# A change to a kernel

A Trainium2 kernel in Tile for eight cores. Each change is traced through the code before it is run; then its result is given, and at the end why.

## The inputs

From the reference program:

~~~python
kernel_name = 'mk_seq_preln_d1_jaxref_r8_8f780b'
~~~

The reference program's inputs, by name, type and shape, before any split over the cores:

~~~text
L0_attn_x: bfloat16 [4, 1024, 128]
L0_attn_ln_w: bfloat16 [128]
L0_attn_ln_b: bfloat16 [128]
L0_attn_wq: bfloat16 [16, 128, 8]
L0_attn_wk: bfloat16 [16, 128, 8]
L0_attn_wv: bfloat16 [16, 128, 8]
L0_attn_wo: bfloat16 [128, 128]
L0_ffn_rw: bfloat16 [8, 128]
L0_ffn_rb: bfloat16 [8]
L0_ffn_w1: bfloat16 [8, 128, 512]
L0_ffn_b1: bfloat16 [8, 512]
L0_ffn_w2: bfloat16 [8, 512, 128]
L0_ffn_b2: bfloat16 [8, 128]
L0_ffn_sw1: bfloat16 [128, 512]
L0_ffn_sb1: bfloat16 [512]
L0_ffn_sw2: bfloat16 [512, 128]
L0_ffn_sb2: bfloat16 [128]
~~~

## The kernel

This version passes the check below. Lines that stand in the diff are not repeated here, as marked.

~~~python
from concourse import mybir, bass
F32 = mybir.dt.float32
BF = mybir.dt.bfloat16
H16 = mybir.dt.float16
U32 = mybir.dt.uint32
I32 = mybir.dt.int32
ACT = mybir.ActivationFunctionType
ALU = mybir.AluOpType
AX = mybir.AxisListType
ET = mybir.EngineType
EPS = 1e-5
CAP = 512.0
SC = 1.0 / (8.0 ** 0.5)
SLO, SHI = 1e-30, 1e30
PAY = 68
def input_shard_spec():
    return {"L0_attn_x": (("core_a", "core_b"), None, None)}
def kernel(tc, ins, outs):
    nc = tc.nc
    pid = nc.partition_id()
    par = pid % 2
    V, G, PE, S = nc.vector, nc.gpsimd, nc.tensor, nc.scalar
    with tc.tile_pool(name="sb", bufs=1) as sb, \
            tc.tile_pool(name="wk", bufs=2) as wk, \
            tc.tile_pool(name="pp", bufs=4) as ppool, \
            tc.tile_pool(name="ps", bufs=1, space=bass.MemoryType.PSUM) as ps:
        xd = ins["L0_attn_x"]
        x_k = sb.tile([128, 8, 128], BF, name="x_k")
        x_o = sb.tile([128, 4, 128], BF, name="x_o")
        x_rows = xd[0]
        x_par = x_rows.rearrange("(t p two) d -> two p t d", two=2, p=128)
        x_blk = x_rows.rearrange("(k p) d -> p k d", p=128)
        nc.sync.dma_start(out=x_k[:, 0:2], in_=x_blk[:, 0:2])
# ... lines 34 to 46 stand in the diff
        nc.sync.dma_start(out=wo_raw[:], in_=ins["L0_attn_wo"][:])
        rw_raw = sb.tile([8, 128], BF, name="rw_raw")
        nc.sync.dma_start(out=rw_raw[:], in_=ins["L0_ffn_rw"][:])
        rb_bc = sb.tile([128, 8], BF, name="rb_bc")
        nc.sync.dma_start(out=rb_bc[:], in_=ins["L0_ffn_rb"][:].rearrange("(o e) -> o e", o=1).broadcast_to([128, 8]))
        w1r = sb.tile([128, 9, 512], BF, name="w1r")
        w1l = sb.tile([128, 9, 512], BF, name="w1l")
        b1r = sb.tile([9, 512], BF, name="b1r")
        w2r = sb.tile([128, 9, 4, 128], BF, name="w2r")
        b2bc = sb.tile([128, 9, 128], BF, name="b2bc")
        nc.sync.dma_start(out=w1r[:, 0:8, :], in_=ins["L0_ffn_w1"][:].rearrange("e d f -> d e f"))
        nc.sync.dma_start(out=w1l[:, 0:8, :], in_=ins["L0_ffn_w1"][:, 127:128, :].rearrange("e o f -> o e f").broadcast_to([128, 8, 512]))
        nc.sync.dma_start(out=w1r[:, 8, :], in_=ins["L0_ffn_sw1"][:])
        nc.sync.dma_start(out=w1l[:, 8, :], in_=ins["L0_ffn_sw1"][127:128, :].broadcast_to([128, 512]))
        nc.sync.dma_start(out=b1r[0:8, :], in_=ins["L0_ffn_b1"][:])
        nc.sync.dma_start(out=b1r[8:9, :], in_=ins["L0_ffn_sb1"][:].rearrange("(o f) -> o f", o=1))
        nc.sync.dma_start(out=w2r[:, 0:8], in_=ins["L0_ffn_w2"][:].rearrange("e (p c) d -> p e c d", c=4))
        nc.sync.dma_start(out=w2r[:, 8], in_=ins["L0_ffn_sw2"][:].rearrange("(p c) d -> p c d", c=4))
        nc.sync.dma_start(out=b2bc[:, 0:8], in_=ins["L0_ffn_b2"][:].rearrange("(o e) f -> o e f", o=1).broadcast_to([128, 8, 128]))
        nc.sync.dma_start(out=b2bc[:, 8], in_=ins["L0_ffn_sb2"][:].rearrange("(o f) -> o f", o=1).broadcast_to([128, 128]))
        mhalf = sb.tile([128, 4], F32, name="mhalf")
        jmp = sb.tile([128, 128], F32, name="jmp")
        bi = sb.tile([128, 16], F32, name="bi")
        mi = sb.tile([128, 64], F32, name="mi")
        iota8 = sb.tile([128, 8], F32, name="iota8")
        id16 = sb.tile([128, 128], H16, name="id16")
        bml = sb.tile([128, 16], F32, name="bml")
        bm = sb.tile([128, 16], H16, name="bm")
# ... lines 75 to 110 stand in the diff
            V.tensor_single_scalar(m127[:, 0:1], jmp[:, 0:1], -126.5, op=ALU.is_ge)
            V.tensor_single_scalar(id32[:], jmp[:], 0.0, op=ALU.is_equal)
        def consts_f():
# ... lines 114 to 119 stand in the diff
        QBD = sb.tile([128, 4, 16, 128], H16, name="QBD")
        zx = sb.tile([128, 4, 128], F32, name="zx")
        x1 = sb.tile([128, 4, 128], F32, name="x1")
        uT = sb.tile([128, 512], H16, name="uT")
        mine = sb.tile([128, PAY], BF, name="mine")
        rwT = sb.tile([128, 8], F32, name="rwT")
        w1c = sb.tile([128, 9, 4, 128], H16, name="w1c")
        prepd = {}
        def prep_lnA(t):
            st = wk.tile([128, 2, 6], F32, name="st")
            mv = wk.tile([128, 2, 2], F32, name="mv")
            for i in range(2):
                V.bn_stats(st[:, i, :], x_k[:, 2 * t + i, :])
            for i in range(2):
                V.bn_aggr(mv[:, i, :], st[:, i, :])
            pw = wk.tile([128, 2], F32, name="pw")
            V.tensor_scalar(pw[:], mv[:, :, 1], 1.0 + EPS, EPS * EPS, ALU.mult, ALU.add)
            rs = wk.tile([128, 2], F32, name="rs")
            G.tensor_tensor(rs[:], pw[:], mhalf[:, 0:2], ALU.pow)
            prepd[t] = (mv, rs)
        def prep_lnB(t):
            mv, rs = prepd[t]
            yn = wk.tile([128, 2, 128], H16, name="yn")
            for i in range(2):
                V.tensor_scalar(yn[:, i], x_k[:, 2 * t + i, :], mv[:, i, 0:1], rs[:, i:i + 1], ALU.subtract, ALU.mult)
            prepd[t] = yn
        def prep_tr(t):
            yn = prepd[t]
            tp = ps.tile([128, 2, 128], H16, name="tp", tag="misc")
            for i in range(2):
                PE.transpose(tp[:, i, :], yn[:, i], id16[:])
            yT = wk.tile([128, 2, 128], H16, name="yT")
            V.tensor_scalar(yT[:], tp[:], ln_wb[:, 0:1], ln_wb[:, 1:2], ALU.mult, ALU.add)
# ... lines 153 to 165 stand in the diff
            qts[t] = QT
        qts = {}
        def qbd(t, h0, h1):
            V.tensor_tensor(QBD[:, t, h0:h1, :], qts[t][:].unsqueeze(1).broadcast_to([128, h1 - h0, 128]), BM[:, h0:h1, :], ALU.mult)
        def prep_v(t):
            yT = prepd[t]
# ... lines 172 to 178 stand in the diff
            for i in range(4):
                V.bn_stats(st[:, i, :], x_o[:, i, :])
            for i in range(4):
                V.bn_aggr(mv[:, i, :], st[:, i, :])
            pw = wk.tile([128, 4], F32, name="pw4")
            V.tensor_scalar(pw[:], mv[:, :, 1], EPS, None, ALU.add)
            rs = wk.tile([128, 4], F32, name="rs4")
            G.tensor_tensor(rs[:], pw[:], mhalf[:], ALU.pow)
            own["mv"], own["rs"] = mv, rs
        own = {}
        def own_z(t):
            mv, rs = own["mv"], own["rs"]
            zt = wk.tile([128, 128], F32, name="zt")
# ... lines 192 to 201 stand in the diff
            G.tensor_tensor(w1c[:, e], w1r[:, e, :].rearrange("p (f c) -> p c f", c=4),
                            w1l[:, e, :].rearrange("p (f c) -> p c f", c=4), ALU.subtract)
            if e == 0:
                G.tensor_copy(b1h[:], b1r[:].rearrange("e (f c) -> e c f", c=4))
            if e == 8:
                nc.sync.dma_start(out=w1c[127:128].rearrange("p e c f -> p e (c f)"), in_=b1h[:].rearrange("e c f -> e (c f)"))
        units = []
        for t in range(4):
            units.append((t, 2 * t, 0, False))
            units.append((t, 2 * t, 1, False))
            units.append((t, 2 * t + 1, 0, True))
            for kb in range(2 * t):
                units.append((t, kb, 0, False))
                units.append((t, kb, 1, False))
# ... lines 216 to 221 stand in the diff
                    o = sc[:, b_, :].rearrange("p (h q) -> p h q", q=64)
                else:
# ... lines 224 to 245 stand in the diff
            t, kb, hg, half = u
            if "a" not in acc:
                acc["a"] = ps.tile([128, 2, 16, 16], F32, name="acc", tag="acc")
            a = acc["a"]
            if t not in acc:
                acc[t] = True
                PE.matmul(a[:, t % 2].rearrange("p a b -> p (a b)"), lhsT=zz[:, 0:128], rhs=zz[:, 0:256], start=True, stop=False, skip_group_check=True)
            if half:
                for h in range(16):
                    PE.matmul(a[:, t % 2, h, 0:9], lhsT=p[:, h, :], rhs=VA[:, kb, h, 0:9], start=False, stop=False, skip_group_check=True)
            else:
                for k in range(8):
                    h = 8 * hg + k
                    PE.matmul(a[:, t % 2, h, 0:9], lhsT=p[:, k * 128:(k + 1) * 128], rhs=VA[:, kb, h, 0:9], start=False, stop=False, skip_group_check=True)
# ... lines 260 to 280 stand in the diff
            at = pd[t]
            atp = ps.tile([128, 128], H16, name="atp", tag="misc")
            PE.transpose(atp[:], at[:].rearrange("p h e -> p (h e)"), id16[:])
            aT = wk.tile([128, 128], H16, name="aT")
            V.tensor_copy(aT[:], atp[:])
            pd[t] = aT
        def post2(t):
            aT = pd[t]
            op = ps.tile([128, 128], F32, name="op", tag="misc")
            PE.matmul(op[:], lhsT=aT[:], rhs=wo_raw[:], start=True, stop=True)
            V.tensor_tensor(x1[:, t, :], op[:], zx[:, t, :], ALU.add)
            st = wk.tile([128, 6], F32, name="st2")
            V.bn_stats(st[:], x1[:, t, :])
            mv = wk.tile([128, 2], F32, name="mv2")
            V.bn_aggr(mv[:], st[:])
            ve = wk.tile([128, 1], F32, name="ve")
            V.tensor_scalar(ve[:], mv[:, 1:2], EPS, None, ALU.add)
            rs = wk.tile([128, 1], F32, name="rs2")
            G.tensor_tensor(rs[:], ve[:], mhalf[:, 0:1], ALU.pow)
            pd[t] = (mv, rs)
        def post2b(t):
            mv, rs = pd[t]
            u = wk.tile([128, 128], F32, name="u")
            V.tensor_scalar(u[:], x1[:, t, :], mv[:, 0:1], rs[:], ALU.subtract, ALU.mult)
            pd[t] = u
        def post3(t):
            u = pd[t]
            up = ps.tile([128, 128], F32, name="up", tag="misc")
            PE.transpose(up[:], u[:], id32[:])
            u32 = wk.tile([128, 128], F32, name="u32")
            V.tensor_copy(u32[:], up[:])
            V.tensor_scalar(uT[:, t * 128:(t + 1) * 128], u32[:], m127[:, 0:1], m127[:, 1:2], ALU.mult, ALU.add)
            pd[t] = u32
        def post4(t):
            u32 = pd[t]
            lg = ps.tile([128, 8], F32, name="lg", tag="misc")
            PE.matmul(lg[:], lhsT=u32[:], rhs=rwT[:], start=True, stop=True)
            lgs = wk.tile([128, 8], F32, name="lgs")
            V.tensor_tensor(lgs[:], lg[:], rb_bc[:], ALU.add)
            mx = wk.tile([128, 8], F32, name="mx")
            V.max(mx[:], lgs[:])
            ix = wk.tile([128, 8], U32, name="ix")
# ... lines 323 to 355 stand in the diff
            at_iter(2, rw_prep)
            at_iter(2, own_ln)
            at_iter(3, own_z, 0)
            at_iter(3, prep_lnB, 2)
            at_iter(4, prep_tr, 2)
            at_iter(4, post0, 0)
            at_iter(5, prep_qk, 2)
            at_iter(6, post1, 0)
# ... lines 364 to 369 stand in the diff
            at_iter(10, post3, 0)
            at_iter(11, post4, 0)
            at_iter(10, own_z, 1)
            at_iter(11, prep_lnA, 3)
            at_iter(12, prep_lnB, 3)
            at_iter(12, guard, 0)
            at_iter(11, post0, 1)
            at_iter(12, post1, 1)
            at_iter(13, post2, 1)
            at_iter(14, post2b, 1)
            at_iter(14, prep_tr, 3)
            at_iter(15, post3, 1)
            at_iter(16, prep_qk, 3)
            at_iter(17, qbd, 3, 0, 8)
            at_iter(18, qbd, 3, 8, 16)
            at_iter(18, prep_v, 3)
            at_iter(17, post4, 1)
            at_iter(19, guard, 1)
            at_iter(18, own_z, 2)
            at_iter(22, post0, 2)
            at_iter(23, post1, 2)
            at_iter(24, post2, 2)
            at_iter(25, post2b, 2)
            at_iter(26, post3, 2)
            at_iter(27, post4, 2)
            at_iter(28, guard, 2)
            at_iter(27, own_z, 3)
            at_iter(29, consts_f)
            for e, n in enumerate((4, 5, 9, 14, 16, 17, 19, 20, 22)):
                at_iter(n, w1_prep, e)
            N = len(units)
            prev = None
            for n, u in enumerate(units):
                p = expo(u, scs.pop(n))
                if n + 2 < N:
# ... lines 405 to 414 stand in the diff
            hsd = {}
            def ffn_hA(e, cps=(0, 1)):
                if e not in hsd:
                    hsd[e] = wk.tile([128, 4, 384], BF, name="hs", bufs=3)
                hs = hsd[e]
                for cp in cps:
                    sc = ps.tile([128, 2, 512], F32, name="sc", tag="sc", bufs=3)
                    for c in range(2):
# ... lines 423 to 529 stand in the diff
                for k in range(ne):
                    for c in range(4):
                        PE.matmul(sc[:, k, c * 128:(c + 1) * 128], lhsT=w1c[:, e + k, c, :], rhs=uT[:, 384:512], start=True, stop=True)
# ... lines 533 to 601 stand in the diff
~~~

## The check

Each version is built for the chip and then run in the instruction-level simulator with its race detector on. The run must end, and the outputs must be finite and agree with the reference within bounds. A version can fail by a data race, a semaphore race, a deadlock, NaN or inf, wrong values, a read of memory that it has not written, or a refusal by the build. The simulator fills memory that was never written with NaN and refuses most reads of bytes that still belong to an earlier tile. Tile gives a tile its slot at its first write; tiles of one tag take their slots in the order in which the code first writes them, while other ready work may be reordered; a deadlock over slots is found when the kernel is built.

## Change 1, to the kernel above

~~~diff
--- before.py
+++ after.py
@@ -34,13 +34,12 @@
         lnwb = sb.tile([128, 2], BF, name="lnwb")
         nc.scalar.dma_start(out=lnwb[:, 0:1], in_=ins["L0_attn_ln_w"][:].rearrange("(p o) -> p o", o=1))
         nc.scalar.dma_start(out=lnwb[:, 1:2], in_=ins["L0_attn_ln_b"][:].rearrange("(p o) -> p o", o=1))
+        nc.scalar.dma_start(out=x_k[:, 2:4], in_=x_blk[:, 2:4])
         wraw = {}
-        for nm, eng in (("q", nc.sync), ("k", nc.scalar), ("v", nc.sync)):
+        for nm, eng in (("q", nc.sync), ("k", nc.sync), ("v", nc.sync)):
             w = sb.tile([128, 16, 8], BF, name="wraw_" + nm)
             eng.dma_start(out=w[:], in_=ins["L0_attn_w" + nm][:].rearrange("h d e -> d h e"))
             wraw[nm] = w[:].rearrange("p h e -> p (h e)")
-            if nm == "k":
-                nc.sync.dma_start(out=x_k[:, 2:4], in_=x_blk[:, 2:4])
         nc.sync.dma_start(out=x_k[:, 4:8], in_=x_blk[:, 4:8])
         nc.sync.dma_start(out=x_o[:], in_=x_par[bass.ds(par, 1)].rearrange("o p t d -> p (o t) d"))
         wo_raw = sb.tile([128, 128], BF, name="wo_raw")
@@ -75,36 +74,39 @@
         BM = sb.tile([128, 16, 128], H16, name="BM")
         ln_wb = sb.tile([128, 2], F32, name="ln_wb")
         cm2 = sb.tile([128, 2, 64], BF, name="cm2")
-        cmask = sb.tile([128, 64], BF, name="cmask")
-        zz = sb.tile([128, 264], BF, name="zz")
+        zz = sb.tile([128, 512], BF, name="zz")
         VA = sb.tile([128, 8, 16, 10], H16, name="VA")
         pz = [sb.tile([128, 16, 128], BF, name="pz%d" % i) for i in range(2)]
         m127 = sb.tile([128, 2], F32, name="m127")
         id32 = sb.tile([128, 128], F32, name="id32")
         strict_m1 = sb.tile([128, 128], BF, name="strict_m1")
         incl_m1 = sb.tile([128, 128], BF, name="incl_m1")
+        avg = sb.tile([128, 128], BF, name="avg")
         onesb = sb.tile([128, 128], BF, name="onesb")
         smask = sb.tile([128, 8, 16], BF, name="smask")
+        idb = sb.tile([128, 128], BF, name="idb")
+        ngm = sb.tile([128, 64], BF, name="ngm")
         def consts_a():
             G.iota(bi[:], pattern=[[-8, 16]], base=0, channel_multiplier=1, allow_small_or_imprecise_dtypes=True)
             G.iota(jmp[:], pattern=[[1, 128]], base=0, channel_multiplier=-1, allow_small_or_imprecise_dtypes=True)
             G.iota(mi[:], pattern=[[2, 64]], base=0, channel_multiplier=-1, allow_small_or_imprecise_dtypes=True)
             G.iota(iota8[:], pattern=[[1, 8]], base=0, channel_multiplier=0, allow_small_or_imprecise_dtypes=True)
+            V.memset(zz[:], 0.0)
             V.memset(mhalf[:], -0.5)
             V.memset(VA[:, :, :, 8:9], 1.0)
-            V.memset(pz[0][:, :, 0:64], 0.0)
             V.tensor_single_scalar(bml[:], bi[:], 7.0, op=ALU.is_le)
             V.scalar_tensor_tensor(bm[:], bi[:], 0.0, bml[:], ALU.is_ge, ALU.mult)
+            V.tensor_single_scalar(id16[:], jmp[:], 0.0, op=ALU.is_equal)
             V.tensor_copy(BM[:, 0:8], bm[:, 0:8].unsqueeze(2).broadcast_to([128, 8, 128]))
-        def consts_b():
-            V.tensor_single_scalar(id16[:], jmp[:], 0.0, op=ALU.is_equal)
+            V.tensor_scalar(cm2[:, 0, :], mi[:], 0.0, -1e30, ALU.is_lt, ALU.mult)
+            V.tensor_scalar(cm2[:, 1, :], mi[:], -1.0, -1e30, ALU.is_lt, ALU.mult)
         def consts_c():
             V.tensor_copy(BM[:, 8:16], bm[:, 8:16].unsqueeze(2).broadcast_to([128, 8, 128]))
+            V.tensor_copy(ngm[:], cm2[:, bass.ds(par, 1), :].rearrange("p o f -> p (o f)"))
+            V.tensor_copy(idb[:], id16[:])
         def consts_d():
-            V.tensor_single_scalar(cm2[:, 0, :], mi[:], 0.0, op=ALU.is_ge)
-            V.tensor_single_scalar(cm2[:, 1, :], mi[:], -1.0, op=ALU.is_ge)
-            V.tensor_copy(cmask[:], cm2[:, bass.ds(par, 1), :].rearrange("p o f -> p (o f)"))
-            V.memset(zz[:], 0.0)
+            V.memset(pz[0][:, :, 0:64], 0.0)
+        def consts_d2():
             V.memset(pz[1][:, :, 0:64], 0.0)
         def consts_e():
             V.tensor_single_scalar(m127[:, 1:2], jmp[:, 0:1], -126.5, op=ALU.is_le)
@@ -114,6 +116,7 @@
             G.tensor_scalar(strict_m1[:], jmp[:], 0.0, 1.0, ALU.is_gt, ALU.subtract)
             G.tensor_scalar(incl_m1[:], jmp[:], 0.0, 1.0, ALU.is_ge, ALU.subtract)
             G.memset(onesb[:], 1.0)
+            G.memset(avg[:], 1.0 / 128.0)
             G.memset(smask[:], 1.0)
             G.memset(smask[:, :, 0:1], 0.0)
         KT = sb.tile([128, 1024], H16, name="KT")
@@ -153,13 +156,13 @@
             prepd[t] = yT
         def prep_qk(t):
             yT = prepd[t]
-            kq = ps.tile([128, 2, 256], F32, name="kq", tag="acc" if t == 0 else "misc")
+            kq = ps.tile([128, 2, 256], F32, name="kq", tag="misc")
             yf = yT[:].rearrange("p a b -> p (a b)")
             PE.matmul(kq[:, 0, :], lhsT=wraw["q"], rhs=yf, start=True, stop=True)
             PE.matmul(kq[:, 1, :], lhsT=wraw["k"], rhs=yf, start=True, stop=True)
             QT = wk.tile([128, 128], H16, name="QT")
             V.tensor_copy(QT[:], kq[:, 0, :].rearrange("p (i two) -> p two i", two=2)[:, bass.ds(par, 1), :].rearrange("p o i -> p (o i)"))
-            if t == 0:
+            if t <= 1:
                 S.copy(KT[:, t * 256:(t + 1) * 256], kq[:, 1, :])
             else:
                 V.tensor_copy(KT[:, t * 256:(t + 1) * 256], kq[:, 1, :])
@@ -172,7 +175,7 @@
             vp = ps.tile([128, 2, 128], F32, name="vp", tag="acc" if t == 0 else "misc")
             for j in range(2):
                 PE.matmul(vp[:, j, :], lhsT=yT[:, j, :], rhs=wraw["v"], start=True, stop=True)
-            V.tensor_copy(VA[:, 2 * t:2 * t + 2, :, 0:8], vp[:].rearrange("p j (h e) -> p j h e", e=8))
+            (S.copy if t == 0 else V.tensor_copy)(VA[:, 2 * t:2 * t + 2, :, 0:8], vp[:].rearrange("p j (h e) -> p j h e", e=8))
         def own_ln():
             st = wk.tile([128, 4, 6], F32, name="st4")
             mv = wk.tile([128, 4, 2], F32, name="mv4")
@@ -192,10 +195,8 @@
             G.tensor_scalar(zt[:], x_o[:, t, :], mv[:, t, 0:1], rs[:, t:t + 1], ALU.subtract, ALU.mult)
             G.tensor_tensor(zx[:, t, :], zt[:], x_o[:, t, :], ALU.add)
         def rw_prep():
-            idb = sb.tile([8, 8], BF, name="idb")
-            V.tensor_copy(idb[:], id16[0:8, 0:8])
             rp = ps.tile([128, 8], BF, name="rp", tag="misc")
-            PE.transpose(rp[:], rw_raw[:], idb[:])
+            PE.transpose(rp[:], rw_raw[:], idb[0:8, 0:8])
             V.tensor_copy(rwT[:], rp[:])
         b1h = sb.tile([9, 4, 128], H16, name="b1h")
         def w1_prep(e):
@@ -216,6 +217,7 @@
         def scores(u):
             t, kb, hg, half = u
             sc = ps.tile([128, 2, 512], F32, name="sc", tag="sc", bufs=3)
+            diag = kb >= 2 * t
             for b_ in range(2):
                 if half:
                     rhs = QBD[:, t, 8 * b_:8 * b_ + 8, 64:128]
@@ -224,22 +226,20 @@
                     h0 = 8 * hg + 4 * b_
                     rhs = QBD[:, t, h0:h0 + 4, :]
                     o = sc[:, b_, :].rearrange("p (h q) -> p h q", q=128)
-                PE.matmul(o, lhsT=KT[:, kb * 128:(kb + 1) * 128], rhs=rhs, start=True, stop=True)
+                PE.matmul(o, lhsT=KT[:, kb * 128:(kb + 1) * 128], rhs=rhs, start=True, stop=not diag)
+            if diag:
+                n = 8 if half else 4
+                for b_ in range(2):
+                    o = sc[:, b_, :].rearrange("p (h q) -> p h q", h=n)[:, :, 0:64]
+                    PE.matmul(o, lhsT=idb[:], rhs=ngm[:].unsqueeze(1).broadcast_to([128, n, 64]), start=False, stop=True, skip_group_check=True)
             return sc
         def expo(u, sc):
             t, kb, hg, half = u
+            if half:
+                S.activation(pz[t % 2][:, :, 64:128], sc[:].rearrange("p a (h q) -> p (a h) q", q=64), ACT.Exp, scale=SC)
+                return pz[t % 2]
             p = ppool.tile([128, 1024], BF, name="p")
             S.activation(p[:], sc[:].rearrange("p a b -> p (a b)"), ACT.Exp, scale=SC)
-            return p
-        def mask(u, p):
-            t, kb, hg, half = u
-            if half:
-                V.tensor_tensor(pz[t % 2][:, :, 64:128], p[:].rearrange("p (h q) -> p h q", q=64),
-                                cmask[:].unsqueeze(1).broadcast_to([128, 16, 64]), ALU.mult)
-                return pz[t % 2]
-            pv = p[:].rearrange("p (h q) -> p h q", q=128)
-            if kb == 2 * t:
-                V.tensor_tensor(pv[:, :, 0:64], pv[:, :, 0:64], cmask[:].unsqueeze(1).broadcast_to([128, 8, 64]), ALU.mult)
             return p
         acc = {}
         def av(u, p):
@@ -260,21 +260,25 @@
         pd = {}
         def post0(t):
             a = acc["a"]
-            aS = wk.tile([128, 16, 9], F32, name="aS")
-            V.tensor_copy(aS[:], a[:, t % 2, :, 0:9])
             rec = wk.tile([128, 16], F32, name="rec")
-            V.reciprocal(rec[:], aS[:, :, 8])
             at = wk.tile([128, 16, 8], H16, name="at")
-            V.tensor_tensor(at[:], aS[:, :, 0:8], rec[:].unsqueeze(2).broadcast_to([128, 16, 8]), ALU.mult)
+            if t < 3:
+                aS = wk.tile([128, 16, 9], F32, name="aS")
+                V.tensor_copy(aS[:], a[:, t % 2, :, 0:9])
+                src = aS
+            else:
+                src = a[:, t % 2]
+            V.reciprocal(rec[:], src[:, :, 8])
+            V.tensor_tensor(at[:], src[:, :, 0:8], rec[:].unsqueeze(2).broadcast_to([128, 16, 8]), ALU.mult)
             pd[t] = at
-            aSd[t] = aS
+            aSd[t] = rec
         aSd = {}
         def guard(t):
-            aS = aSd[t]
+            rec = aSd[t]
             okl = wk.tile([128, 16], F32, name="okl")
-            V.tensor_single_scalar(okl[:], aS[:, :, 8], SLO, op=ALU.is_ge)
+            V.tensor_single_scalar(okl[:], rec[:], SLO, op=ALU.is_ge)
             ok = wk.tile([128, 16], F32, name="ok")
-            V.scalar_tensor_tensor(ok[:], aS[:, :, 8], SHI, okl[:], ALU.is_le, ALU.mult)
+            V.scalar_tensor_tensor(ok[:], rec[:], SHI, okl[:], ALU.is_le, ALU.mult)
             with nc.allow_low_precision("counts up to 16 are exact in bf16"):
                 V.tensor_reduce(mine[:, 64 + t:65 + t], ok[:], AX.X, ALU.add)
         def post1(t):
@@ -323,33 +327,38 @@
             V.max_index(ix[:], mx[:], lgs[:])
             ixf = wk.tile([128, 2], F32, name="ixf")
             V.tensor_copy(ixf[:], ix[:, 0:2])
-            V.tensor_tensor(mine[:, 16 * t:16 * t + 16].rearrange("p (s e) -> p s e", s=2), iota8[:].unsqueeze(1).broadcast_to([128, 2, 8]),
+            V.tensor_tensor(mine[:, 0:64].rearrange("p (s t e) -> p s t e", s=2, t=4)[:, :, t, :], iota8[:].unsqueeze(1).broadcast_to([128, 2, 8]),
                             ixf[:].unsqueeze(2).broadcast_to([128, 2, 8]), ALU.is_equal)
         with tc.manual_schedule():
             consts_a()
+            wps = ps.tile([128, 512], F32, name="wps", tag="acc")
+            def warm(k, n=512):
+                for _ in range(k):
+                    PE.matmul(wps[:, 0:n], lhsT=zz[:, 0:128], rhs=zz[:, 0:n], start=True, stop=True)
+            warm(9)
             prep_lnA(0)
-            consts_b()
             V.tensor_copy(ln_wb[:], lnwb[:])
+            prep_lnA(1)
             prep_lnB(0)
             prep_tr(0)
+            warm(1)
+            prep_lnB(1)
             prep_qk(0)
             qbd(0, 0, 4)
             qbd(0, 4, 8)
             scs = {0: scores(units[0])}
-            prep_lnA(1)
+            prep_tr(1)
+            prep_v(0)
             consts_c()
             qbd(0, 8, 16)
             scs[1] = scores(units[1])
-            prep_v(0)
-            prep_lnB(1)
-            prep_tr(1)
-            consts_d()
             first = {t: min(i for i, u in enumerate(units) if u[0] == t) for t in range(4)}
             side = {}
             def at_iter(n, f, *a):
                 side.setdefault(n, []).append((f, a))
             at_iter(0, prep_qk, 1)
             at_iter(0, qbd, 1, 0, 8)
+            at_iter(0, consts_d)
             at_iter(1, prep_v, 1)
             at_iter(1, qbd, 1, 8, 16)
             at_iter(2, prep_lnA, 2)
@@ -364,6 +373,7 @@
             at_iter(6, qbd, 2, 0, 8)
             at_iter(7, prep_v, 2)
             at_iter(7, consts_e)
+            at_iter(3, consts_d2)
             at_iter(8, post2, 0)
             at_iter(9, post2b, 0)
             at_iter(7, qbd, 2, 8, 16)
@@ -405,10 +415,9 @@
                     scs[n + 2] = scores(units[n + 2])
                 for f, a in side.get(n, []):
                     f(*a)
-                pm = mask(u, p)
                 if prev is not None:
                     av(*prev)
-                prev = (u, pm)
+                prev = (u, p)
             av(*prev)
             M = sb.tile([128, 4, 9], F32, name="M")
             ysb = {}
@@ -423,107 +432,114 @@
                         PE.matmul(sc[:, c, 0:384], lhsT=w1c[:, e, 2 * cp + c, :], rhs=uT[:, 0:384], start=True, stop=True)
                     S.activation(hs[:, 2 * cp:2 * cp + 2, :], sc[:, :, 0:384], ACT.Gelu)
             yps = {}
-            def ymm(e):
+            def ymm(e, bias=False):
                 hs = hsd.pop(e)
                 y = ps.tile([128, 3, 128], F32, name="y", tag="acc")
+                if bias:
+                    PE.matmul(y[:], lhsT=avg[:], rhs=b2bc[:, e].unsqueeze(1).broadcast_to([128, 3, 128]), start=True, stop=False, skip_group_check=True)
                 for k in range(3):
                     for c in range(4):
-                        PE.matmul(y[:, k, :], lhsT=hs[:, c, k * 128:(k + 1) * 128], rhs=w2r[:, e, c, :], start=(c == 0), stop=(c == 3))
+                        PE.matmul(y[:, k, :], lhsT=hs[:, c, k * 128:(k + 1) * 128], rhs=w2r[:, e, c, :], start=(c == 0 and not bias), stop=(c == 3), skip_group_check=bias)
                 yps[e] = y
             def yev(e):
-                yy = sb.tile([128, 3, 128], F32, name="ysb%d" % e)
+                yy = sb.tile([128, 3, 128], BF, name="ysb%d" % e)
                 V.tensor_tensor(yy[:], yps.pop(e)[:], b2bc[:, e].unsqueeze(1).broadcast_to([128, 3, 128]), ALU.add)
                 ysb[e] = yy
-            def comb(e, t):
-                V.scalar_tensor_tensor(x1[:, t, :], ysb[e][:, t, :], M[:, t, e:e + 1], x1[:, t, :], ALU.mult, ALU.add)
+            ys = {}
+            def prod(e, split):
+                src = ysb[e] if e in ysb else yps.pop(e)
+                pr = wk.tile([128, 3, 128], BF, name="pr", bufs=4)
+                mb = M[:, :, e:e + 1]
+                if split:
+                    V.tensor_tensor(pr[:, 0:2], src[:, 0:2], mb[:, 0:2].broadcast_to([128, 2, 128]), ALU.mult)
+                    G.tensor_tensor(pr[:, 2], src[:, 2], mb[:, 2].broadcast_to([128, 128]), ALU.mult)
+                else:
+                    V.tensor_tensor(pr[:], src[:], mb[:, 0:3].broadcast_to([128, 3, 128]), ALU.mult)
+                return pr
+            def psum_add(e, pr):
+                if "s" not in ys:
+                    ys["s"] = ps.tile([128, 4, 128], F32, name="ysum", tag="misc")
+                PE.matmul(ys["s"][:, 0:3], lhsT=idb[:], rhs=pr[:], start=(e == 0), stop=(e == 8), skip_group_check=True)
             every = sb.tile([128, 8, PAY], BF, name="every")
             def exchange():
                 with tc.collective(replica_groups=[list(range(8))], shared_outs=[every[:]], sems=1) as cc:
                     (recv,) = cc.sems
                     inc = cc.remote_dma_broadcast_einops(every[:], mine[:], remote_sem=recv, repeat="R p f -> S p R f")
                     cc.wait_inc(recv, inc, acquire=[every[:]])
-            ev5 = every[:, :, 0:64].rearrange("p r (t s e) -> p r t s e", t=4, s=2)
-            E1 = ev5[:, :, :, 0, :]
-            E2 = ev5[:, :, :, 1, :]
+            evh = every[:].rearrange("p (b h) f -> p b h f", h=2)
+            def Eh(k, h):
+                return evh[:, :, h, 32 * k:32 * k + 32]
+            E1 = every[:, :, 0:32]
+            E2 = every[:, :, 32:64]
             rt = {}
-            def prefix(Ebh, key):
+            def te(x):
+                return x.rearrange("p b (t e) -> p b t e", e=8)
+            def prefix_a(A0, A1, key):
                 s1 = wk.tile([128, 8, 16], BF, name="s1")
-                s1v = s1[:].rearrange("p e (b t) -> p b t e", t=4)
-                for b_ in range(4):
-                    V.tensor_tensor(s1v[:, b_], Ebh[:, b_, 0], Ebh[:, b_, 1], ALU.add)
+                V.tensor_tensor(s1[:].rearrange("p e (b t) -> p b t e", t=4), te(A0), te(A1), ALU.add)
                 inc_ = wk.tile([128, 8, 16], BF, name="inc_")
                 V.tensor_tensor_scan(inc_[:].rearrange("p e b -> p (e b)"), smask[:].rearrange("p e b -> p (e b)"),
                                      s1[:].rearrange("p e b -> p (e b)"), 0.0, ALU.mult, ALU.add)
+                rt["s" + key] = (A0, A1, s1, inc_)
+            def prefix_b(key, total):
+                A0, A1, s1, inc_ = rt["s" + key]
+                P = ps.tile([128, 33, 8], F32, name="P" + key, tag="misc")
+                Pv = P[:, 0:32, :].rearrange("p (b h t) e -> p h b t e", b=4, h=2)
+                s1v = s1[:].rearrange("p e (b t) -> p b t e", t=4)
                 incv = inc_[:].rearrange("p e (b t) -> p b t e", t=4)
-                P = ps.tile([128, 33, 8], F32, name="P" + key, tag="misc")
-                Pv = P[:, 0:32, :].rearrange("p (b h t) e -> p b h t e", b=4, h=2)
-                PE.matmul(P[:].rearrange("p a e -> p (a e)"), lhsT=zz[:, 0:128], rhs=zz[:], start=True, stop=False, skip_group_check=True)
-                def mm(out, lhsT, rhs):
-                    PE.matmul(out, lhsT=lhsT, rhs=rhs, start=False, stop=False, skip_group_check=True)
-                for b_ in range(4):
-                    mm(Pv[:, b_, 0], strict_m1[:], s1v[:, b_])
-                    mm(Pv[:, b_, 1], strict_m1[:], Ebh[:, b_, 1])
-                    mm(Pv[:, b_, 1], incl_m1[:], Ebh[:, b_, 0])
-                    mm(Pv[:, b_, 0], onesb[:], incv[:, b_])
-                    mm(Pv[:, b_, 1], onesb[:], incv[:, b_])
-                mm(P[:, 32, :], onesb[:], inc_[:, :, 15])
+                def mm(out, lhsT, rhs, st):
+                    PE.matmul(out, lhsT=lhsT, rhs=rhs, start=st, stop=False, skip_group_check=True)
+                mm(Pv[:, 0], strict_m1[:], s1v, True)
+                mm(Pv[:, 1], strict_m1[:], te(A1), True)
+                mm(Pv[:, 1], incl_m1[:], te(A0), False)
+                mm(Pv[:, 0], onesb[:], incv, False)
+                mm(Pv[:, 1], onesb[:], incv, False)
+                if total:
+                    mm(P[:, 32, :], onesb[:], inc_[:, :, 15], True)
                 rt["P" + key] = P
-            def bh(x):
-                return x.rearrange("p (b h) t e -> p b h t e", h=2)
-            def route1a():
-                prefix(bh(E1), "1")
             def route1b():
                 P1 = rt["P1"]
-                tmp = wk.tile([128, 8, 4, 8], F32, name="tmp")
-                V.tensor_tensor(tmp[:], P1[:, 0:32, :].rearrange("p (r t) e -> p r t e", t=4), E1, ALU.mult)
-                posp = wk.tile([128, 32], F32, name="posp")
-                V.tensor_reduce(posp[:], tmp[:].rearrange("p r t e -> p (r t) e"), AX.X, ALU.add)
-                ovf = sb.tile([128, 32], F32, name="ovf")
-                V.tensor_single_scalar(ovf[:], posp[:], CAP, op=ALU.is_ge)
+                ovE = wk.tile([128, 8, 32], BF, name="ovE")
+                V.scalar_tensor_tensor(ovE[:], P1[:, 0:32, :].rearrange("p (r t) e -> p r (t e)", t=4), CAP, E1, ALU.is_ge, ALU.mult)
+                ovf = sb.tile([128, 32], BF, name="ovf")
+                with nc.allow_low_precision("sums of one-hots"):
+                    V.tensor_reduce(ovf[:], ovE[:].rearrange("p r (t e) -> p (r t) e", e=8), AX.X, ALU.add)
+                E2m = sb.tile([128, 8, 32], BF, name="E2m")
+                V.tensor_tensor(te(E2m[:]), te(E2), ovf[:].rearrange("p (r t) -> p r t", t=4).unsqueeze(3).broadcast_to([128, 8, 4, 8]), ALU.mult)
+                E2h = E2m[:].rearrange("p (b h) f -> p b h f", h=2)
+                prefix_a(E2h[:, :, 0], E2h[:, :, 1], "2")
                 used = sb.tile([128, 8], F32, name="used")
                 V.tensor_single_scalar(used[:], P1[:, 32, :], CAP, op=ALU.min)
-                E2m = sb.tile([128, 32, 8], BF, name="E2m")
-                V.tensor_tensor(E2m[:].rearrange("p (r t) e -> p r t e", t=4), E2,
-                                ovf[:].rearrange("p (r t) -> p r t", t=4).unsqueeze(3).broadcast_to([128, 8, 4, 8]), ALU.mult)
-                rt.update(ovf=ovf, used=used, E2m=E2m)
-            def route2a():
-                prefix(rt["E2m"][:].rearrange("p (b h t) e -> p b h t e", b=4, h=2), "2")
+                kp = sb.tile([128, 4, 8], F32, name="kp")
+                V.tensor_tensor(kp[:].rearrange("p t e -> p (t e)"), E1[:, bass.ds(pid, 1)].rearrange("p o f -> p (o f)"),
+                                ovE[:, bass.ds(pid, 1)].rearrange("p o f -> p (o f)"), ALU.subtract)
+                rt.update(ovf=ovf, used=used, E2m=E2m, kp=kp)
             def route2b():
-                ovf, used, E2m = rt["ovf"], rt["used"], rt["E2m"]
-                P2 = rt["P2"]
+                ovf, used, E2m, kp, P2 = rt["ovf"], rt["used"], rt["E2m"], rt["kp"], rt["P2"]
                 ow = bass.ds(pid * 4, 4)
-                e1o = wk.tile([128, 4, 8], F32, name="e1o")
-                V.tensor_copy(e1o[:], E1[:, bass.ds(pid, 1)].rearrange("p o t e -> p (o t) e"))
-                e2o = wk.tile([128, 4, 8], F32, name="e2o")
-                V.tensor_copy(e2o[:], E2m[:, ow, :])
-                oo = wk.tile([128, 4], F32, name="oo")
-                V.tensor_copy(oo[:], ovf[:, ow])
+                e2o = E2m[:, bass.ds(pid, 1)].rearrange("p o (t e) -> p (o t) e", e=8)
                 pu = wk.tile([128, 4, 8], F32, name="pu")
                 V.tensor_tensor(pu[:], P2[:, ow, :], used[:].unsqueeze(1).broadcast_to([128, 4, 8]), ALU.add)
-                V.tensor_tensor(pu[:], pu[:], e2o[:], ALU.mult)
+                V.tensor_tensor(pu[:], pu[:], e2o, ALU.mult)
                 val = wk.tile([128, 4], F32, name="val")
                 V.tensor_reduce(val[:], pu[:], AX.X, ALU.add)
                 tk = wk.tile([128, 4], F32, name="tk")
                 V.tensor_single_scalar(tk[:], val[:], CAP, op=ALU.is_lt)
-                t2 = wk.tile([128, 4], F32, name="t2")
-                V.tensor_tensor(t2[:], tk[:], oo[:], ALU.mult)
-                V.tensor_tensor(M[:, :, 8], oo[:], t2[:], ALU.subtract)
-                a1 = wk.tile([128, 4, 8], F32, name="a1")
-                V.tensor_tensor(a1[:], e1o[:], oo[:].unsqueeze(2).broadcast_to([128, 4, 8]), ALU.mult)
-                V.tensor_tensor(a1[:], e1o[:], a1[:], ALU.subtract)
-                V.tensor_tensor(e2o[:], e2o[:], t2[:].unsqueeze(2).broadcast_to([128, 4, 8]), ALU.mult)
-                V.tensor_tensor(M[:, :, 0:8], a1[:], e2o[:], ALU.add)
+                V.scalar_tensor_tensor(M[:, :, 8], val[:], CAP, ovf[:, ow], ALU.is_ge, ALU.mult)
+                m2 = wk.tile([128, 4, 8], F32, name="m2")
+                V.tensor_tensor(m2[:], e2o, tk[:].unsqueeze(2).broadcast_to([128, 4, 8]), ALU.mult)
+                V.tensor_tensor(M[:, :, 0:8], m2[:], kp[:], ALU.add)
             odst = outs[0][:].rearrange("b (t p h) d -> t p b (h d)", t=4, h=2)
             def gather(t):
                 outt = sb.tile([128, 128], BF, name="out%d" % t)
-                V.tensor_copy(outt[:], x1[:, t, :])
+                V.tensor_tensor(outt[:], ys["s"][:, t], x1[:, t, :], ALU.add)
                 al = sb.tile([128, 8, 128], BF, name="all%d" % t)
                 with tc.collective(replica_groups=[list(range(8))], shared_outs=[al[:]], sems=1) as cc:
                     (recv,) = cc.sems
                     inc = cc.remote_dma_broadcast_einops(al[:], outt[:], remote_sem=recv, repeat="R p f -> S p R f")
                     cc.wait_inc(recv, inc, acquire=[al[:]])
                 nc.sync.dma_start(out=odst[t], in_=al[:].rearrange("p (b h) d -> p b (h d)", h=2))
-            hB, yB = {}, {}
+            hB = {}
             def ffn_hB(e):
                 ne = min(2, 9 - e)
                 sc = ps.tile([128, 2, 512], F32, name="sc", tag="sc", bufs=3)
@@ -533,69 +549,91 @@
                 hs = wk.tile([128, 2, 4, 128], BF, name="hsB", bufs=3)
                 S.activation(hs[:, 0:ne].rearrange("p a c f -> p a (c f)"), sc[:, 0:ne, :], ACT.Gelu)
                 hB[e] = hs
+            prB = {}
             def ymmB(e):
                 ne = min(2, 9 - e)
-                y = ps.tile([128, 2, 128], F32, name="yB", tag=("misc", "acc")[(e // 2) % 2])
+                y = ps.tile([128, 2, 128], F32, name="yB", tag="acc")
                 hs = hB.pop(e)
+                PE.matmul(y[:, 0:ne], lhsT=avg[:], rhs=b2bc[:, e:e + ne], start=True, stop=False, skip_group_check=True)
                 for k in range(ne):
                     for c in range(4):
-                        PE.matmul(y[:, k, :], lhsT=hs[:, k, c, :], rhs=w2r[:, e + k, c, :], start=(c == 0), stop=(c == 3))
-                yB[e] = y
-            def combB(e):
-                ne = min(2, 9 - e)
-                yy = wk.tile([128, 2, 128], F32, name="yyB")
-                V.tensor_tensor(yy[:, 0:ne], yB.pop(e)[:, 0:ne], b2bc[:, e:e + ne], ALU.add)
-                for k in range(ne):
-                    V.scalar_tensor_tensor(x1[:, 3, :], yy[:, k, :], M[:, 3, e + k:e + k + 1], x1[:, 3, :], ALU.mult, ALU.add)
+                        PE.matmul(y[:, k, :], lhsT=hs[:, k, c, :], rhs=w2r[:, e + k, c, :], start=False, stop=(c == 3), skip_group_check=True)
+                pr = wk.tile([128, 2, 128], BF, name="prB")
+                V.tensor_tensor(pr[:, 0:ne], y[:, 0:ne], M[:, 3, e:e + ne].unsqueeze(2).broadcast_to([128, ne, 128]), ALU.mult)
+                prB[e] = pr
+            def addB(e):
+                for k in range(min(2, 9 - e)):
+                    PE.matmul(ys["s"][:, 3], lhsT=idb[:], rhs=prB[e][:, k], start=(e + k == 0), stop=(e + k == 8), skip_group_check=True)
             post0(3)
             ffn_hA(0)
             post1(3)
+            post2(3)
+            ffn_hA(1, (0,))
             guard(3)
-            post2(3)
-            ffn_hA(1)
-            ymm(0)
             post2b(3)
+            ffn_hA(1, (1,))
             post3(3)
-            yev(0)
-            ffn_hA(2, (0,))
             post4(3)
             exchange()
-            ffn_hA(2, (1,))
+            ymm(0)
+            yev(0)
+            ffn_hA(2)
             ymm(1)
             yev(1)
+            prefix_a(Eh(0, 0), Eh(0, 1), "1")
             ffn_hA(3)
             ymm(2)
+            prefix_b("1", True)
             yev(2)
-            route1a()
             ffn_hA(4)
+            route1b()
             ymm(3)
             yev(3)
-            route1b()
-            route2a()
             ffn_hA(5)
+            prefix_b("2", False)
             ymm(4)
+            route2b()
             yev(4)
-            route2b()
-            for e in range(6, 9):
-                ffn_hA(e)
-                ymm(e - 1)
-                yev(e - 1)
-                for ee in ((0, 1), (2, 3), (4, 5))[e - 6]:
-                    for t in range(3):
-                        comb(ee, t)
+            ffn_hA(6)
+            ymm(5)
+            yev(5)
+            prs = {}
+            for e in (0, 1):
+                prs[e] = prod(e, True)
+            ffn_hA(7)
+            ymm(6, True)
+            for e in (0, 1):
+                psum_add(e, prs[e])
+            prs[6] = prod(6, False)
+            for e in (2, 3):
+                prs[e] = prod(e, True)
+            ffn_hA(8)
+            ymm(7, True)
+            for e in (6, 2, 3):
+                psum_add(e, prs[e])
+            prs[7] = prod(7, False)
+            for e in (4, 5):
+                prs[e] = prod(e, True)
             ffn_hB(0)
-            ymm(8)
-            yev(8)
+            ffn_hB(2)
+            ymm(8, True)
+            for e in (7, 4, 5):
+                psum_add(e, prs[e])
+            prs[8] = prod(8, False)
+            ffn_hB(4)
+            ymmB(0)
+            psum_add(8, prs[8])
             for t in range(3):
-                for e in range(6, 9):
-                    comb(e, t)
                 gather(t)
-                ffn_hB(2 + 2 * t)
-                ymmB(2 * t)
-                combB(2 * t)
+            ffn_hB(6)
+            ymmB(2)
+            addB(0)
             ffn_hB(8)
+            ymmB(4)
+            addB(2)
             ymmB(6)
-            combB(6)
+            addB(4)
             ymmB(8)
-            combB(8)
+            addB(6)
+            addB(8)
             gather(3)
~~~

### Trace

1. The diff, in order.
- Loads: `x_k[:, 2:4]` moves to the scalar queue, and the k weights move to sync.
- Constants: `cmask` goes; `zz` grows to 512 columns; `avg`, `idb` and `ngm` are new. `consts_b` is folded into `consts_a`, `cm2` becomes an additive mask, `consts_c` gains the writes of `ngm` and `idb`, and `consts_d2` is split off.
- `prep_qk`, `prep_v`: `kq` always uses tag "misc"; some evacuations move to ScalarE.
- `rw_prep`: uses `idb[0:8, 0:8]`.
- `scores`/`expo`/`mask`: masking moves into PSUM by a second matmul with `idb` and `ngm`; `mask` is removed.
- `post0`/`guard`: t = 3 reads PSUM directly; the guard tests `rec`.
- `mine`: layout becomes (s, t, e).
- Start-up: new order, with warm-up matmuls into `wps`, tag "acc".
- Expert tail: `ysum` in tag "misc", products in bf16, bias through `avg`, prefix and routing rewritten.

2. Loads. The block written is still `x_k[:, 2:4]` from `x_blk[:, 2:4]`; only the queue differs. Its reader, `prep_lnA(1)`, is VectorE work on the same tile, so Tile puts the DMA's completion wait there. `wraw["k"]` keeps its buffer. This hunk closes.

3. Warm-up. `warm(9)` reads `zz[:, 0:128]` and `zz[:, 0:512]`. Is `zz` filled? `V.memset(zz[:], 0.0)` is in `consts_a()`, called before `warm(9)`. The output is 512 fp32 columns, 2 KiB, one bank. The next "acc" tile is `vp` in `prep_v(0)`, first written after `warm(1)`, the last use of `wps`. The slot order is wps, vp, acc, so no cycle appears.

4. Tag "misc" at start-up. The order is `tp`(0), `kq`(0), `tp`(1). `tp`(0) is consumed by the `yT` write before `kq`(0) is written. `kq`(0) is consumed by the QT copy and the KT copy before `tp`(1). The single slot passes along. `yT` has two buffers and holds t = 0 and t = 1 while `prep_v(0)` still reads the first, which fits.

5. The mask arithmetic. `cm2[:, 0, :]` is (mi < 0) * -1e30, the complement of the old `is_ge`. After the matmul a masked score is about -1e30; times SC (0.354) its exponential is 0. An unmasked entry adds a zero. For a full unit n = 4, so `o` is [128, 4, 64] of each bank; for a half unit n = 8, [128, 8, 64]. Both match `ngm` broadcast to [128, n, 64]. `diag = kb >= 2 * t` covers the two units at kb = 2t and the half unit at 2t + 1, as the removed `mask` did. In the first matmul start is set, which sets the bits of all 512 columns; the second has start=False and adds, by the PSUM page of the Trainium skill. The arithmetic is right provided the operands hold data.

6. Who writes `idb` and `ngm` before their first read? The first reader is found by running the start-up by hand:
- `consts_a()` writes bi, jmp, mi, iota8, zz, mhalf, VA's ones column, bml, bm, id16, BM[:, 0:8] and both halves of cm2. It writes neither `idb` nor `ngm`.
- `warm(9)`, `prep_lnA(0)`, the `ln_wb` copy, `prep_lnA(1)`, `prep_lnB(0)`, `prep_tr(0)`, `warm(1)`, `prep_lnB(1)`, `prep_qk(0)`: none touches the two tiles. The transpose uses `id16`.
- `qbd(0, 0, 4)` and `qbd(0, 4, 8)` write QBD only.
- `scs = {0: scores(units[0])}` comes next. `units[0]` is (0, 0, 0, False), so `diag` is 0 >= 0, true. The added lines run `PE.matmul(o, lhsT=idb[:], rhs=ngm[:].unsqueeze(1).broadcast_to([128, n, 64]), start=False, ...)` for b_ = 0 and 1.
- Then `prep_tr(1)`, `prep_v(0)`, and only then `consts_c()`, with `V.tensor_copy(ngm[:], cm2[:, bass.ds(par, 1), :]...)` and `V.tensor_copy(idb[:], id16[:])`.

7. Could anything place the writes earlier? The block is `tc.manual_schedule()`, and dependencies are taken from the order in which the code issues accesses: a read issued before the write gives a write-after-read edge, so `consts_c`'s copies wait for the matmuls rather than precede them. `idb` and `ngm` are `sb.tile` names of their own, written nowhere else in the printed lines. `rw_prep` no longer creates its own `idb` and runs at iteration 2. So both operands of the two mask matmuls of unit 0 are bytes never written, and on every schedule.

8. The second call, `scs[1] = scores(units[1])`, is after `consts_c()`, with `qbd(0, 8, 16)` between. It and later units read filled tiles. Unit 0 alone is hit, on all eight cores.

9. Tail, briefly. `ysum` takes "misc" at the first `psum_add`, after `route2b` has read `P2`; `yB` is on "acc" only, so no later "misc" tile waits behind `ysum`. `psum_add` starts with e = 0 over columns 0:3; `addB` later starts in column block 3 of the same bank, which clears bits of blocks 0 to 2, but `psum_add(8, prs[8])` has already ended those sums, and clearing bits leaves data. In `ymmB` the bias matmul carries start and the rest accumulate.

10. Guard. It now bounds the reciprocal by 1e-30 and 1e30, a symmetric range, and the bounds keep their meaning. For t = 3 the reciprocal and product each take one PSUM input, which VectorE may do.

11. Weighing. The read in step 6 is certain and comes in the first score tile, ahead of everything in the tail. Never-written bytes are NaN in the simulator, so NaN in the exponentials would be the consequence if the read were let through; the first event, however, is the read itself of tiles that have no written contents. The forecast is that this version fails at the mask matmul of `units[0]`, on `idb` and `ngm`.

Verdict before the run: it reads memory that it has not written, or goes out of bounds (chance of passing: 4 in 100).

### Result

The version read memory that it had not written, or went out of bounds.

~~~text
concourse.bass_interp.WorkerFailure: Worker process crashed during simulation: 1 (exit code 1), 2 (exit code 1), 3 (exit code 1), 4 (exit code 1), 5 (exit code 1), 6 (exit code 1), 7 (exit code 1), 8 (exit code 1)
Worker 1 raised RuntimeError: Attempt to read data for sbuf tensor idb_171 (id: 42) accessed memory that's uninitialized
(The other workers' errors are in this exception's `raised`, and on stderr.)
~~~

## Why change 1 failed

Another version passed the same check. Against the failing version:

~~~diff
--- before.py
+++ after.py
@@ -100,10 +100,10 @@
             V.tensor_copy(BM[:, 0:8], bm[:, 0:8].unsqueeze(2).broadcast_to([128, 8, 128]))
             V.tensor_scalar(cm2[:, 0, :], mi[:], 0.0, -1e30, ALU.is_lt, ALU.mult)
             V.tensor_scalar(cm2[:, 1, :], mi[:], -1.0, -1e30, ALU.is_lt, ALU.mult)
+            V.tensor_copy(ngm[:], cm2[:, bass.ds(par, 1), :].rearrange("p o f -> p (o f)"))
+            V.tensor_copy(idb[:], id16[:])
         def consts_c():
             V.tensor_copy(BM[:, 8:16], bm[:, 8:16].unsqueeze(2).broadcast_to([128, 8, 128]))
-            V.tensor_copy(ngm[:], cm2[:, bass.ds(par, 1), :].rearrange("p o f -> p (o f)"))
-            V.tensor_copy(idb[:], id16[:])
         def consts_d():
             V.memset(pz[0][:, :, 0:64], 0.0)
         def consts_d2():
@@ -226,7 +226,7 @@
                     h0 = 8 * hg + 4 * b_
                     rhs = QBD[:, t, h0:h0 + 4, :]
                     o = sc[:, b_, :].rearrange("p (h q) -> p h q", q=128)
-                PE.matmul(o, lhsT=KT[:, kb * 128:(kb + 1) * 128], rhs=rhs, start=True, stop=not diag)
+                PE.matmul(o, lhsT=KT[:, kb * 128:(kb + 1) * 128], rhs=rhs, start=True, stop=True)
             if diag:
                 n = 8 if half else 4
                 for b_ in range(2):
@@ -490,10 +490,10 @@
                 def mm(out, lhsT, rhs, st):
                     PE.matmul(out, lhsT=lhsT, rhs=rhs, start=st, stop=False, skip_group_check=True)
                 mm(Pv[:, 0], strict_m1[:], s1v, True)
-                mm(Pv[:, 1], strict_m1[:], te(A1), True)
+                mm(Pv[:, 0], onesb[:], incv, False)
+                mm(Pv[:, 1], onesb[:], incv, True)
+                mm(Pv[:, 1], strict_m1[:], te(A1), False)
                 mm(Pv[:, 1], incl_m1[:], te(A0), False)
-                mm(Pv[:, 0], onesb[:], incv, False)
-                mm(Pv[:, 1], onesb[:], incv, False)
                 if total:
                     mm(P[:, 32, :], onesb[:], inc_[:, :, 15], True)
                 rt["P" + key] = P
~~~

The message names `idb`. Change 1 adds to `scores` a second matmul for diagonal units, with `lhsT=idb[:]` and `rhs=ngm[:].unsqueeze(1).broadcast_to([128, n, 64])`. Both tiles get their contents only in `consts_c()`, through `V.tensor_copy(idb[:], id16[:])` and the copy into `ngm`. The start-up issues `scs = {0: scores(units[0])}` first, then `prep_tr(1)`, `prep_v(0)` and only then `consts_c()`. `units[0]` is (0, 0, 0, False), so `kb >= 2 * t` is 0 >= 0 and the mask matmul runs.

Tile takes dependencies from the order of accesses as the code issues them. The copies therefore come after that read, and no wait can bring them forward. The rule is in the message: `idb` "accessed memory that's uninitialized". `ngm` is equally unwritten at that point; `idb` is the one reported.

The first repair hunk moves both copies to the end of `consts_a()`, after `id16` and both halves of `cm2` are written and before any `scores` call. That cures the reported fault, since the data now exists before its reader. The other two hunks, the `stop` flag in `scores` and the matmul order in `prefix_b`, do not change when `idb` or `ngm` is written.

A chip would not be safe either. By the code's order, the first unit's masked score columns would have a product of whatever SBUF held added to them, on every core; not run on a chip.

The trace in hindsight. The forecast was right. Step 6 decided it, by listing each start-up call up to `scores(units[0])` and finding no writer of `idb` or `ngm`; step 7 rightly excluded an earlier placement. The result settles this read for `idb`; `ngm` was not reached by the message. Steps 9 and 10 stay untested in this version, because the run stopped in the first score tile. Step 9 also leaves out a second fault, in `prefix_b`. There `mm(Pv[:, 1], strict_m1[:], te(A1), True)` starts in the same bank while the sum in `Pv[:, 0]` is still open. By the PSUM page of the Trainium skill a start clears the written-bits of the whole bank, so the later `mm(Pv[:, 0], onesb[:], incv, False)` would overwrite that partial sum instead of adding to it. The last repair hunk finishes `Pv[:, 0]` before it starts `Pv[:, 1]`; the failing run never reached this code.

To carry over. When a change adds a constant operand to a helper called during a hand-ordered start-up, find the helper's first call and check that the constant's write is issued before it, not merely before the main loop.
